# Ordering the vector engine's first read of each hidden layer by its own issue order in a three-layer compressed interaction kernel with hand-placed semaphores

A Trainium2 kernel in raw Bass, reviewed for correctness before it was run.

## The reference

~~~python
import numpy as np
import jax
import jax.numpy as jnp
def _softmax(x, axis=-1):
    return jax.nn.softmax(x, axis=axis)
def _gelu(x):
    return jax.nn.gelu(x, approximate=True)
def _silu(x):
    return jax.nn.silu(x)
def _sigmoid(x):
    return jax.nn.sigmoid(x)
def _layernorm(x, axis=-1, eps=1e-05):
    m = jnp.mean(x, axis=axis, keepdims=True)
    v = jnp.var(x, axis=axis, keepdims=True)
    return (x - m) / jnp.sqrt(v + eps)
def _scatter_add(tgt, idx, src, axis=0):
    return tgt.at[idx].add(src)
def _segment_sum(src, seg, n):
    return jax.ops.segment_sum(src, seg, n)
kernel_name = 'mk_rec_standalone_d1_rec_r8_55eb64'
def setup_inputs(seed: int=0):
    np.random.seed(seed)
    _w = jnp.asarray
    def _rec_inputs():
        import jax
        import jax.numpy as jnp
        _rk = jax.random.key(seed)
        r_x = -0.000849101 + 1.0004 * jax.random.normal(jax.random.fold_in(_rk, 1), (512, 39, 16), jnp.float32)
        return r_x
    r_x = _rec_inputs()
    def _L0_rec_setup():
        import jax, jax.numpy as jnp
        import numpy as np
        LAYER_SIZES = [128, 128, 128]
        F0 = 39
        D = 16
        B = 256
        key = jax.random.key(seed)
        ks = jax.random.split(key, 4)
        field_nums = [F0, LAYER_SIZES[0] // 2, LAYER_SIZES[1] // 2]
        x = jax.random.normal(ks[0], (B, F0, D), dtype=jnp.float32)
        W0 = jax.random.normal(ks[1], (F0 * field_nums[0], LAYER_SIZES[0]), dtype=jnp.float32) * 0.05
        W1 = jax.random.normal(ks[2], (F0 * field_nums[1], LAYER_SIZES[1]), dtype=jnp.float32) * 0.05
        W2 = jax.random.normal(ks[3], (F0 * field_nums[2], LAYER_SIZES[2]), dtype=jnp.float32) * 0.05
        b0 = jnp.zeros((LAYER_SIZES[0],), jnp.float32)
        b1 = jnp.zeros((LAYER_SIZES[1],), jnp.float32)
        b2 = jnp.zeros((LAYER_SIZES[2],), jnp.float32)
        return {'x': x, 'W0': W0, 'W1': W1, 'W2': W2, 'b0': b0, 'b1': b1, 'b2': b2}
    _L0_rec_all = _L0_rec_setup()
    _L0_rec_in = {k: v for k, v in _L0_rec_all.items() if k in ('W0', 'W1', 'W2', 'b0', 'b1', 'b2')}
    del _L0_rec_all
    return {'r_x': r_x, 'L0_rec_W0': _L0_rec_in['W0'], 'L0_rec_W1': _L0_rec_in['W1'], 'L0_rec_W2': _L0_rec_in['W2'], 'L0_rec_b0': _L0_rec_in['b0'], 'L0_rec_b1': _L0_rec_in['b1'], 'L0_rec_b2': _L0_rec_in['b2']}
def reference(r_x, L0_rec_W0, L0_rec_W1, L0_rec_W2, L0_rec_b0, L0_rec_b1, L0_rec_b2):
    import jax
    import jax.numpy as jnp
    def _L0_rec_ref(x, W0, W1, W2, b0, b1, b2):
        import jax, jax.numpy as jnp
        import numpy as np
        LAYER_SIZES = [128, 128, 128]
        F0 = 39
        D = 16
        B = 256
        Ws = [W0, W1, W2]
        bs = [b0, b1, b2]
        h = x
        outs = []
        n_layers = len(LAYER_SIZES)
        for i, S in enumerate(LAYER_SIZES):
            Fk = h.shape[1]
            Wr = Ws[i].reshape(F0, Fk, S)
            out = jax.nn.relu(jnp.einsum('bfd,bgd,fgs->bsd', x, h, Wr) + bs[i][None, :, None])
            if i != n_layers - 1:
                h, direct = (out[:, :S // 2], out[:, S // 2:])
            else:
                direct = out
            outs.append(direct)
        result = jnp.concatenate(outs, axis=1)
        return jnp.sum(result, axis=-1)
    y = _L0_rec_ref(r_x, L0_rec_W0, L0_rec_W1, L0_rec_W2, L0_rec_b0, L0_rec_b1, L0_rec_b2)
    return y
_drawn_inputs = setup_inputs
def setup_inputs(seed=0):
    import zlib
    import numpy as np
    out = dict(_drawn_inputs(seed))
    spreads = {'L0_rec_b0': (0.0, 0.308), 'L0_rec_b1': (0.0, 0.481), 'L0_rec_b2': (0.0, 0.486)}
    factors = {}
    for name, (base, spread) in spreads.items():
        noise = np.random.default_rng([zlib.crc32(name.encode()), seed]).standard_normal(out[name].shape)
        drawn = base * np.exp(spread * noise) if base else spread * noise
        out[name] = jnp.asarray(drawn.astype(out[name].dtype))
    for name, factor in factors.items():
        out[name] = (out[name] * factor).astype(out[name].dtype)
    return out
~~~

## The kernel before

This version failed with a data race:

~~~text
PsumBankConflict: PSUM bank conflict (core 0): DVE READ(h1) and the earlier Activation WRITE(h1) both use PSUM bank 4, partitions 0-31, and nothing orders them: the earlier instruction is Activation instruction #16 and engine DVE is only synchronized with Activation instructions through #11. Two engines may not access one 2048-byte PSUM bank within the same 32-partition quadrant at the same time, reads included and whether or not their bytes overlap (here partitions 0-63 on Activation and 0-127 on DVE): the bank is one single-ported RAM per partition and the hardware does not arbitrate. On trn2 the NEFF runs to completion and NRT reports TRAINIUM_NC_ERROR_TYPE_PSUM_COLLISION (NRT_EXEC_COMPLETED_WITH_ERR, code 1004), a colliding read can return corrupted data and a colliding Activation or DVE write is mostly dropped; measured for every pairing of a PE write, an Activation read or write and a DVE read or write in one block, clean across quadrants and across banks. Order the two with a semaphore wait, or put them on different banks. (neuron-cc's scheduler fences such pairs, in a pass concourse does not run; Tile serializes the accesses to each PSUM bank.)
Prior Instruction I-3654 : ACT Activation wait:S[split_used]>=3 out=[dt.float32@h1_set:[[512, 64], [1, 512]]] in=[dt.float32@acc1_set+32768:[[512, 64], [1, 512]], dt.float32@bias_set+193:[[3, 64], [1, 1]], 1, 0] func=ActivationFunctionType.Relu  update:S[h1_ready]++1
[cut]
~~~

~~~python
from contextlib import ExitStack
import concourse.bass as bass
from concourse import mybir
F32 = mybir.dt.float32
F32R = mybir.dt.float32r
ALU = mybir.AluOpType
ACT = mybir.ActivationFunctionType
AX_X = mybir.AxisListType.X
FIELDS = 39
DIM = 16
BATCH = 512
SIZE = 128
HALF = SIZE // 2
COLS = BATCH * DIM
N = 512
BLOCKS = COLS // N
PAIRS = BLOCKS // 2
LOOP = 4
assert LOOP % 2 == 0 and (BLOCKS - 4) % LOOP == 0
BB = N // DIM
T0 = -(-FIELDS * (FIELDS - 1) // 2 // 128) + 1
LOW_WEIGHTS = 64
SQUARE_FIELD = [*range(FIELDS), *range(LOW_WEIGHTS - FIELDS), *range(FIELDS), *range(LOW_WEIGHTS - FIELDS, FIELDS)]
T12 = -(-FIELDS // 2)
G = 2
TILES = (T0, T12, T12)
KINDS = ("VPWS", "PWPWPPVPPV", "PPWPVPPWPV")
G12 = len(KINDS[1])
SCHEDULE = "111112100122221001212222"
ORDER_0 = "00W 01W 02W 03W 11W 13W 10W 12W 16W 14W 15P 17W 18P 19V"
ORDER_1 = ("00W 01W 02W 22W 27W 20W 21P 10P 11W 12V 23P 03S 13W 14P 24V 15P 16V 25P 17P 18P 19V "
           "26P 28P 29V")
PRODUCTS_0 = "00W 01W 02W 03W 11W 13W 10W 12W 15P 16W 14W 18P 17W 19V"
PRODUCTS_1 = ("00W 01W 02W 21P 22W 27W 20W 10P 11W 12V 23P 03S 13W 14P 24V 15P 16V 25P 17P 18P 19V "
              "26P 28P 29V")
SPLIT2_AT_1 = 0
UNDER1_AT, UNDER2_AT = (0, 11), (1, 5)
WHOLE_RING, RAW_RING, HI_RING, LO_RING = 4, 4, 6, 4
V_LAG = 2
WARM = 12
XREP_AT = 5
SQUARE_AT = 9
SQUARE_LOW_AT = 12
RELU0_AT = 21
RELU1_AT = 0
RELU2_AT = 3
SUM1_AT = 7
SUM2_AT = 8
assert KINDS[1][-1] == KINDS[2][-1] == "V"
def steps(schedule):
    seen, full = [0, 0, 0], []
    for c in schedule:
        layer = int(c)
        full.append((layer, seen[layer], KINDS[layer][seen[layer]]))
        seen[layer] += 1
    assert seen == [len(k) for k in KINDS]
    return full
STEP = steps(SCHEDULE)
BEGIN = {-1: [(0, g, "W") for g in range(len(KINDS[0]))],
         0: [(int(e[0]), int(e[1]), e[2]) for e in ORDER_0.split()],
         1: [(int(e[0]), int(e[1]), e[2]) for e in ORDER_1.split()]}
def turns(j):
    if j == 0 or j == 1:
        names = (ORDER_0, ORDER_1)[j].split()
        return [names.index(e) for e in (PRODUCTS_0, PRODUCTS_1)[j].split()]
    return range(len(order(j)))
def order(j):
    if isinstance(j, int):
        return [e for e in BEGIN.get(j, STEP) if 0 <= j + (1, 0, -1)[e[0]] < BLOCKS]
    return STEP
def before(kinds, j, pos):
    here = sum(e[2] in kinds for e in order(j)[:pos])
    if isinstance(j, int):
        return here + sum(e[2] in kinds for i in range(-1, j) for e in order(i))
    return before(kinds, 3, 0) + (j - 3) * sum(e[2] in kinds for e in STEP) + here
def first_of(j, layer):
    return next(g for l, g, _ in order(j) if l == layer)
def tiles_of(layer, g):
    return range(G * g, min(G * g + G, TILES[layer]))
def rows_of(layer, t):
    if layer == 0:
        return 128 if t < T0 - 1 else len(SQUARE_FIELD)
    return 128
def row_fields():
    fields = [f for f in range(FIELDS) for _ in range(3)]
    return fields + list(range(128 - len(fields)))
def pair_places():
    fields = row_fields()
    room = [[(p, t) for t in range(T0 - 1) for p in range(128) if fields[p] == f] for f in range(FIELDS)]
    held = [[] for _ in range(FIELDS)]
    def put(pair, tried):
        for f in pair:
            if f not in tried:
                tried.add(f)
                if len(held[f]) < len(room[f]):
                    held[f].append(pair)
                    return True
                for other in list(held[f]):
                    if put(other, tried):
                        held[f].remove(other)
                        held[f].append(pair)
                        return True
        return False
    for a in range(FIELDS):
        for b in range(a + 1, FIELDS):
            assert put((a, b), set())
    return [(p, t, f, pair[0] + pair[1] - f) for f in range(FIELDS) for (p, t), pair in zip(room[f], held[f])]
def weight_places():
    place, n = {}, {"split": 0, "whole": 0}
    for layer, g, kind in sorted(STEP):
        for t in tiles_of(layer, g):
            if kind != "W":
                place[layer, t] = n["split"]
                n["split"] += 1
            elif layer:
                place[layer, t] = n["whole"]
                n["whole"] += 1
            else:
                place[layer, t] = t
    return place, n["split"], n["whole"]
PLACE, N_SPLIT, N_WHOLE = weight_places()
SPLIT_TILES = [[t for l, g, k in sorted(STEP) if l == layer and k != "W" for t in tiles_of(l, g)]
               for layer in range(3)]
SPLIT_FROM = [PLACE[layer, ts[0]] for layer, ts in enumerate(SPLIT_TILES)]
SPLIT_COUNT = [len(ts) for ts in SPLIT_TILES]
SPLIT0 = [(PLACE[0, tiles_of(0, g)[0]], tiles_of(0, g)) for g, k in enumerate(KINDS[0]) if k != "W"]
WHOLE_FROM = [None] + [min(PLACE[layer, t] for g, k in enumerate(KINDS[layer]) if k == "W" for t in tiles_of(layer, g))
                       for layer in (1, 2)]
FOLD = (range(0, G), range(G, 2 * G), range(2 * G, T0))
assert sorted(e[:2] for e in BEGIN[1]) == sorted(e[:2] for e in STEP)
assert sorted(e[:2] for e in BEGIN[0]) == sorted(e[:2] for e in STEP if e[0] < 2)
assert len(SPLIT0) > 0 and SPLIT_COUNT[1] <= 16 and SPLIT_COUNT[2] <= 16
def cin(nc, x, x0, w0a, w0b, w0c, w1, w2, w1_whole, w2_whole, b, out):
    with ExitStack() as ctx:
        def sb(name, shape, dt=F32):
            return ctx.enter_context(nc.sbuf_tensor(name, shape, dt))
        def psum(name, shape):
            return ctx.enter_context(nc.psum_tensor(name, shape, F32))
        def sem(name):
            return ctx.enter_context(nc.semaphore(name))
        w0_tail = sb("w0_tail", [128, T0 - 2 * G, SIZE])
        w_whole = sb("w_whole", [128, N_WHOLE, SIZE])
        w_hi = sb("w_hi", [128, N_SPLIT, SIZE], F32R)
        w_lo = sb("w_lo", [128, N_SPLIT, SIZE], F32R)
        bias = sb("bias", [128, 3])
        xfirst = sb("xfirst", [128, 1 + T0, N])
        xshift = xfirst[:, 1:1 + T0, :]
        xwide = sb("xwide", [128, 2, T12, N])
        z_whole = sb("z_whole", [128, WHOLE_RING, G, N])
        z_raw = sb("z_raw", [128, RAW_RING, G, N])
        z_hi = sb("z_hi", [128, HI_RING, G, N], F32R)
        z_lo = sb("z_lo", [128, LO_RING, G, N], F32R)
        squares = sb("squares", [128, N], F32R)
        direct = sb("direct", [128, 2, N])
        last = sb("last", [128, N])
        sums01 = sb("sums01", [128, BATCH])
        sums2 = sb("sums2", [128, BATCH])
        acc = [psum(f"acc{l}", [128, N]) for l in range(3)]
        h = [psum("h0", [128, N]), psum("h1", [128, N])]
        xrep_psum = psum("xrep_psum", [128, N])
        z_psum = psum("z_psum", [128, G, N])
        stage = [None, xwide[:, 1, T12 - 4:T12, :].rearrange("p a (b s) -> p (a b) s", s=SIZE),
                 xwide[:, 1, T12 - 8:T12 - 4, :].rearrange("p a (b s) -> p (a b) s", s=SIZE)]
        xsecond = xwide[:, 1, 0:1 + T0, :]
        w0_head = sums2[:].rearrange("p (t s) -> p t s", s=SIZE)
        zeros = z_hi[:, HI_RING - 1, 0, :]
        w0_parts = z_raw[:].rearrange("p a g n -> p (a g n)")
        w0_part = [w0_parts[:, 2 * ts[0] * SIZE:2 * (ts[-1] + 1) * SIZE].rearrange("p (e t s) -> p e t s", e=2, s=SIZE)
                   for ts in FOLD]
        w0_in = [sem(f"w0_in{k}") for k in range(len(FOLD))]
        w0_folded = sem("w0_folded")
        w_staged = [None, sem("w1_staged"), sem("w2_staged")]
        w_whole_in = [None, sem("w1_whole_in"), sem("w2_whole_in")]
        w_hi_made = sem("w_hi_made")
        w_lo_made = sem("w_lo_made")
        w0_third_made = sem("w0_third_made")
        w1_lo_made = sem("w1_lo_made")
        w2_lo_made = sem("w2_lo_made")
        bias_in = sem("bias_in")
        xfirst_in = sem("xfirst_in")
        xlast_in = sem("xlast_in")
        xfirst_head_in = [sem("xfirst_head_in0"), sem("xfirst_head_in1")]
        xsecond_in = [sem(f"xsecond_in{g}") for g in range(3)]
        xw_in = [[sem(f"xw_in{p}_{g}") for g in range(G12)] for p in range(2)]
        made = {k: sem(f"z_made_{k}") for k in "WPV"}
        hi_made = sem("hi_made")
        lo_made = {"P": sem("lo_made_P"), "V": sem("lo_made_V")}
        square_x_in = sem("square_x_in")
        square_made = sem("square_made")
        square_lo_made = sem("square_lo_made")
        square_used = sem("square_used")
        whole_used = sem("whole_used")
        split_used = sem("split_used")
        xrep_ready = sem("xrep_ready")
        h_ready = [sem("h0_ready"), sem("h1_ready")]
        acc_read = [sem(f"acc_read{l}") for l in range(3)]
        summed = sem("summed")
        zero_set = sem("zero_set")
        zeros_made = sem("zeros_made")
        out_sent = sem("out_sent")
        def step_of(pair, par):
            return 2 * pair + 1 + par
        def slot(kinds, pair, par, pos, ring):
            j = step_of(pair, par)
            return before(kinds, j if isinstance(j, int) else 3 + par, pos) % ring
        for kinds, ring in (("W", WHOLE_RING), ("P", RAW_RING), ("PV", HI_RING), ("PV", LO_RING)):
            assert LOOP * sum(e[2] in kinds for e in STEP) % ring == 0
        def w0_of(ts):
            first, tensor = (0, w0_head) if ts[-1] < 2 * G else (2 * G, w0_tail)
            return tensor[:, ts[0] - first:ts[-1] + 1 - first, :]
        def has_squares(j):
            return not isinstance(j, int) or (0, len(KINDS[0]) - 1, "S") in order(j)
        def place_of(j, layer):
            return [e[:2] for e in order(j)].index((layer, len(KINDS[layer]) - 1))
        def made_all(j, layer):
            at = max(i for i, e in enumerate(order(j)) if e[0] == layer and e[2] != "S")
            kind = order(j)[at][2]
            return made[kind], before(kind, j, at) + 1
        def ready(eng, semaphore, value):
            if not isinstance(value, int) or value > 0:
                eng.wait_ge(semaphore, value)
        def take(eng, z, hi, lo, layer, g):
            n = len(tiles_of(layer, g))
            return eng.tensor_tensor(lo[:, 0:n, :], z[:, 0:n, :], hi[:, 0:n, :].bitcast(F32), ALU.subtract)
        block = ctx.enter_context(nc.Block())
        @block.sync
        def _(sp):
            def load_first(j, landed, slots=range(1 + T0), tile=xfirst):
                src = bass.AP(x0.tensor, x0.offset + 128 * (1 + T0) * N * j + N * slots[0],
                              [[(1 + T0) * N, 128], [1, len(slots) * N]])
                sp.dma_start(tile[:, slots[0]:slots[-1] + 1, :], src).then_inc(landed, 16)
            def load_wide(j, half, g):
                src = bass.AP(x.tensor, x.offset + 128 * T12 * N * j + 128 * G * N * g, [[G * N, 128], [1, G * N]])
                sp.dma_start(xwide[:, half, G * g:G * (g + 1), :], src).then_inc(xw_in[half][g], 16)
            def refill(pair, par):
                j = step_of(pair, par)
                for pos, (layer, g, kind) in enumerate(order(j)):
                    if layer == 0 and g == len(KINDS[0]) - 1 and not (isinstance(j, int) and j + 2 >= BLOCKS):
                        sp.wait_ge(*made_all(j, 0))
                        load_first(j + 2, xfirst_in, range(0, T0))
                        if kind == "S":
                            sp.wait_ge(square_lo_made, before("S", j, pos) + 1)
                        load_first(j + 2, square_x_in, range(T0, 1 + T0))
                    if layer == 2 and not (isinstance(j, int) and j + 1 >= BLOCKS):
                        sp.wait_ge(made[kind], before(kind, j, pos) + 1)
                        load_wide(j + 1, par, g)
            load_first(0, xfirst_head_in[0], range(0, 1 + G))
            sp.dma_start(w0_part[0], w0a).then_inc(w0_in[0], 16)
            sp.dma_start(w0_part[1], w0b).then_inc(w0_in[1], 16)
            load_first(0, xfirst_head_in[1], range(1 + G, 1 + 2 * G))
            sp.dma_start(w0_part[2], w0c).then_inc(w0_in[2], 16)
            sp.dma_start(bias[:], b).then_inc(bias_in, 16)
            load_first(0, xfirst_in, range(1 + 2 * G, T0))
            load_first(0, xlast_in, range(T0, 1 + T0))
            load_first(1, xsecond_in[0], range(0, 1 + G), xsecond)
            load_first(1, xsecond_in[1], range(1 + G, 1 + 2 * G), xsecond)
            load_first(1, xsecond_in[2], range(1 + 2 * G, 1 + T0), xsecond)
            wide = [order(0)[pos][1] for pos in turns(0) if order(0)[pos][0] == 1]
            load_wide(0, 0, wide[0])
            sp.dma_start(w_whole[:, 0:WHOLE_FROM[2], :], w1_whole).then_inc(w_whole_in[1], 16)
            load_wide(0, 0, wide[1])
            sp.dma_start(stage[1][:, 0:SPLIT_COUNT[1], :], w1).then_inc(w_staged[1], 16)
            for g in wide[2:]:
                load_wide(0, 0, g)
            sp.wait_ge(*made_all(-1, 0))
            load_first(2, xfirst_head_in[0], range(0, 1 + G))
            sp.dma_start(stage[2][:, 0:SPLIT_COUNT[2], :], w2).then_inc(w_staged[2], 16)
            load_first(2, xfirst_head_in[1], range(1 + G, 1 + 2 * G))
            load_first(2, xfirst_in, range(1 + 2 * G, T0))
            load_first(2, square_x_in, range(T0, 1 + T0))
            sp.dma_start(w_whole[:, WHOLE_FROM[2]:N_WHOLE, :], w2_whole).then_inc(w_whole_in[2], 16)
            sp.wait_ge(*made_all(0, 0))
            for g in range(G12 - 4):
                load_wide(1, 1, g)
            sp.wait_ge(w1_lo_made, 2)
            sp.wait_ge(whole_used, before("W", 1, 0))
            for g in range(G12 - 2, G12):
                load_wide(1, 1, g)
            sp.wait_ge(w2_lo_made, 2)
            sp.wait_ge(whole_used, before("W", 1, 6))
            for g in range(G12 - 4, G12 - 2):
                load_wide(1, 1, g)
            for par in range(2):
                refill(0, par)
            with sp.Fori(1, PAIRS - 2) as pair:
                for par in range(2):
                    refill(pair, par)
            for par in range(2):
                refill(PAIRS - 2, par)
            done = BATCH - BB
            sp.wait_ge(summed, 2 * BLOCKS - 1)
            sp.dma_start(out[0:HALF, :], sums01[HALF:SIZE, :]).then_inc(out_sent, 16)
            sp.dma_start(out[HALF:SIZE, :], sums01[0:HALF, :]).then_inc(out_sent, 16)
            sp.dma_start(out[SIZE:2 * SIZE, 0:done], sums2[:, 0:done]).then_inc(out_sent, 16)
            sp.wait_ge(summed, 2 * BLOCKS + 1)
            sp.dma_start(out[SIZE:2 * SIZE, done:BATCH], sums2[:, done:BATCH]).then_inc(out_sent, 16)
            sp.wait_ge(out_sent, 64)
        @block.vector
        def _(dve):
            def products(pair, par, pos):
                j = step_of(pair, par)
                layer, g, kind = order(j)[pos]
                if kind == "S":
                    return
                n = len(tiles_of(layer, g))
                rows = rows_of(layer, G * g)
                if layer == 0:
                    if isinstance(j, int) and j == -1:
                        if g < len(xfirst_head_in):
                            dve.wait_ge(xfirst_head_in[g], 16)
                        elif g == len(xfirst_head_in):
                            dve.wait_ge(xfirst_in, 16)
                        else:
                            dve.wait_ge(xlast_in, 16)
                    elif isinstance(j, int) and j == 0:
                        if g < len(xsecond_in):
                            dve.wait_ge(xsecond_in[g], 16)
                    elif isinstance(j, int) and j == 1:
                        if g == 0:
                            dve.wait_ge(xrep_ready, 1)
                        if g < len(xfirst_head_in):
                            dve.wait_ge(xfirst_head_in[g], 32)
                        elif g == len(xfirst_head_in):
                            dve.wait_ge(xfirst_in, 32)
                    elif g == 0:
                        dve.wait_ge(xrep_ready, j)
                        dve.wait_ge(xfirst_in, 16 * (j + 1))
                    if isinstance(j, int) and j < 1:
                        tile = xfirst if j < 0 else xsecond
                        in0 = tile[0:rows, 0:1, :].to_broadcast([rows, n, N])
                        in1 = tile[0:rows, 1 + G * g:1 + G * g + n, :]
                    else:
                        in0 = xrep_psum[0:rows, None, :].to_broadcast([rows, n, N])
                        in1 = xshift[0:rows, G * g:G * g + n, :]
                    if g == len(KINDS[0]) - 1:
                        in0 = in1
                elif layer == 1:
                    if g == first_of(j, 1):
                        dve.wait_ge(h_ready[0], 2 * (j + 1))
                    dve.wait_ge(xw_in[1 - par % 2][g], 16 * (pair + par // 2 + par % 2 + 1))
                    in0 = h[0][:, None, :].to_broadcast([128, n, N])
                    in1 = xwide[:, 1 - par % 2, G * g:G * g + n, :]
                else:
                    if g == first_of(j, 2):
                        dve.wait_ge(h_ready[1], 2 * j)
                    in0 = h[1][:, None, :].to_broadcast([128, n, N])
                    in1 = xwide[:, par % 2, G * g:G * g + n, :]
                number = before(kind, j, pos)
                if kind == "W":
                    ready(dve, whole_used, number - WHOLE_RING + 1)
                    dst = z_whole[0:rows, slot("W", pair, par, pos, WHOLE_RING), 0:n, :]
                elif kind == "P":
                    ready(dve, lo_made["P"], number - RAW_RING + 1)
                    dst = z_raw[0:rows, slot("P", pair, par, pos, RAW_RING), 0:n, :]
                else:
                    ready(dve, lo_made["V"], number)
                    dst = z_psum[0:rows, 0:n, :]
                nc.vector.tensor_tensor(dst, in0, in1, ALU.mult).then_inc(made[kind], 1)
            def subtract(pair, par, pos):
                j = step_of(pair, par)
                layer, g, _ = order(j)[pos]
                number = before("PV", j, pos)
                dve.wait_ge(hi_made, number + 1)
                ready(dve, split_used, number - LO_RING + 1)
                take(nc.vector, z_psum,
                     z_hi[:, slot("PV", pair, par, pos, HI_RING)],
                     z_lo[:, slot("PV", pair, par, pos, LO_RING)], layer, g).then_inc(lo_made["V"], 1)
            def sum_direct(j, half):
                dve.wait_ge(acc_read[1], j + 1)
                nc.vector.tensor_reduce(sums01[:, bass.ds(BB * j, BB)],
                                        direct[:, half, :].rearrange("p (b d) -> p b d", d=DIM),
                                        AX_X, ALU.add).then_inc(summed, 1)
            def sum_last(j):
                dve.wait_ge(acc_read[2], j + 1)
                nc.vector.tensor_reduce(sums2[:, bass.ds(BB * j, BB)],
                                        last[:].rearrange("p (b d) -> p b d", d=DIM),
                                        AX_X, ALU.add).then_inc(summed, 1)
            def sum_last_half(k):
                dve.wait_ge(acc_read[2], BLOCKS + k)
                first = BB * (BLOCKS - 1) + BB // 2 * k
                nc.vector.tensor_reduce(sums2[:, first:first + BB // 2],
                                        last[:, N // 2 * k:N // 2 * (k + 1)].rearrange("p (b d) -> p b d", d=DIM),
                                        AX_X, ALU.add).then_inc(summed, 1)
            def step(pair, par):
                j = step_of(pair, par)
                late = []
                if (not isinstance(j, int) or j > 1) and order(j - 1)[-1][2] == "V":
                    late.append((V_LAG - 1, *((pair, par - 1) if par else (pair - LOOP // 2, LOOP - 1)), len(order(j - 1)) - 1))
                for pos in turns(j) if isinstance(j, int) else range(len(order(j))):
                    kind = order(j)[pos][2]
                    while late and (kind == "V" or pos > late[0][0]):
                        subtract(*late.pop(0)[1:])
                    if isinstance(j, int) and (j, pos) == UNDER1_AT:
                        split_under(1, w1_lo_made, len(SPLIT0) + 1)
                    if isinstance(j, int) and (j, pos) == UNDER2_AT:
                        split_under(2, w2_lo_made, len(SPLIT0) + 2)
                    if pos == SUM1_AT and not (isinstance(j, int) and j < 1):
                        sum_direct(j - 1, par % 2)
                    if pos == SUM2_AT and not (isinstance(j, int) and j < 2):
                        sum_last(j - 2)
                    products(pair, par, pos)
                    if kind == "V":
                        late.append((pos + V_LAG, pair, par, pos))
                kept = order(j)[-1][2] == "V" and not (isinstance(j, int) and j == 0)
                for p in late[:-1] if kept else late:
                    subtract(*p[1:])
            def split_under(layer, made_low, hi_count):
                under, n = slice(HALF, 128), SPLIT_COUNT[layer] - 1
                dve.wait_ge(w_hi_made, hi_count)
                nc.vector.tensor_tensor(w_hi[under, SPLIT_FROM[layer] + n, :], stage[layer][under, n, :],
                                        w_hi[under, SPLIT_FROM[layer] + n, :].bitcast(F32),
                                        ALU.subtract).then_inc(made_low, 1)
            def fold(k):
                ts = FOLD[k]
                dve.wait_ge(w0_in[k], 16)
                nc.vector.tensor_tensor(w0_of(ts), w0_part[k][:, 0], w0_part[k][:, 1], ALU.add).then_inc(w0_folded, 1)
            zero = z_whole[:, WHOLE_RING - 1, 0, :]
            nc.vector.memset(zero, 0.0).then_inc(zero_set, 1)
            dve.wait_ge(zero_set, 1)
            nc.vector.tensor_copy(zeros, zero).then_inc(zeros_made, 1)
            dve.wait_ge(zeros_made, 1)
            products(-1, 0, 0)
            fold(0)
            fold(1)
            products(-1, 0, 1)
            fold(2)
            for pos in range(2, len(order(-1))):
                products(-1, 0, pos)
            a, third = SPLIT0[-1][0], slice(LOW_WEIGHTS, LOW_WEIGHTS + FIELDS)
            dve.wait_ge(w_hi_made, len(SPLIT0))
            nc.vector.tensor_tensor(w_hi[third, a, :], w0_of([T0 - 1])[third, 0, :], w_hi[third, a, :].bitcast(F32),
                                    ALU.subtract).then_inc(w0_third_made, 1)
            step(-1, 1)
            for par in range(2):
                step(0, par)
            with dve.Fori(0, (BLOCKS - 4) // LOOP) as turn:
                for par in range(LOOP):
                    step(LOOP // 2 * turn + 1, par)
            for par in range(2):
                step(PAIRS - 1, par)
            subtract(PAIRS - 1, 1, len(order(BLOCKS)) - 1)
            for k in range(2):
                sum_last_half(k)
        @block.gpsimd
        def _(pool):
            def subtract(pair, par, pos):
                j = step_of(pair, par)
                layer, g, _ = order(j)[pos]
                number = before("PV", j, pos)
                if has_squares(j) and not any(e[2] == "P" for e in order(j)[SQUARE_LOW_AT:pos]) and pos >= SQUARE_LOW_AT:
                    pool.wait_ge(square_lo_made, before("S", j, place_of(j, 0)) + 1)
                pool.wait_ge(hi_made, number + 1)
                ready(pool, split_used, number - LO_RING + 1)
                take(nc.gpsimd, z_raw[:, slot("P", pair, par, pos, RAW_RING)],
                     z_hi[:, slot("PV", pair, par, pos, HI_RING)],
                     z_lo[:, slot("PV", pair, par, pos, LO_RING)], layer, g).then_inc(lo_made["P"], 1)
            def square_low(j):
                n = before("S", j, place_of(j, 0))
                pool.wait_ge(lo_made["P"], before("P", j, SQUARE_LOW_AT))
                pool.wait_ge(square_made, 2 * n + 2)
                nc.gpsimd.tensor_tensor(squares[0:FIELDS, :], xshift[0:FIELDS, T0 - 1, :],
                                        squares[0:FIELDS, :].bitcast(F32), ALU.subtract).then_inc(square_lo_made, 1)
            def step(pair, par):
                j = step_of(pair, par)
                for pos, (layer, g, kind) in enumerate(order(j)):
                    if isinstance(j, int) and j == 1 and pos == SPLIT2_AT_1:
                        split_layer(2, len(SPLIT0) + 2).then_inc(w2_lo_made, 1)
                    if pos == SQUARE_LOW_AT and has_squares(j):
                        square_low(j)
                    if kind == "P":
                        subtract(pair, par, pos)
            def split(raw, a, n, rows, hi_count):
                pool.wait_ge(w_hi_made, hi_count)
                return nc.gpsimd.tensor_tensor(w_lo[0:rows, a:a + n, :], raw, w_hi[0:rows, a:a + n, :].bitcast(F32),
                                               ALU.subtract)
            def split_layer(layer, hi_count):
                n = SPLIT_COUNT[layer] - 1
                return split(stage[layer][:, 0:n, :], SPLIT_FROM[layer], n, 128, hi_count)
            for i, (a, ts) in enumerate(SPLIT0[:-1]):
                split(w0_of(ts), a, len(ts), 128, i + 1).then_inc(w_lo_made, 1)
            split_layer(1, len(SPLIT0) + 1).then_inc(w1_lo_made, 1)
            step(-1, 1)
            for par in range(2):
                step(0, par)
            with pool.Fori(0, (BLOCKS - 4) // LOOP) as turn:
                for par in range(LOOP):
                    step(LOOP // 2 * turn + 1, par)
            for par in range(2):
                step(PAIRS - 1, par)
        @block.tensor
        def _(pe):
            def contract(pair, par, pos):
                j = step_of(pair, par)
                layer, g, kind = order(j)[pos]
                ts = tiles_of(layer, g)
                last_g = g == len(KINDS[layer]) - 1
                first_g = g == first_of(j, layer)
                bank = layer
                if isinstance(j, int) and (layer, j) in ((0, 0), (2, BLOCKS)):
                    bank = 2 - layer
                dst = acc[bank][:, :]
                number = before(kind, j, pos)
                def matmul(w, z, t, first, final):
                    rows = rows_of(layer, t)
                    if w is None:
                        weights = w0_of([t])[0:rows, 0, :]
                    else:
                        weights = w[0:rows, PLACE[layer, t] - (SPLIT_FROM[layer] if w is stage[layer] else 0), :]
                    return nc.tensor.matmul(dst, weights, z[0:rows, t - G * g, :],
                                            start=first and first_g and t == G * g,
                                            stop=final and t == TILES[layer] - 1)
                stacked = ts[-1] if layer and last_g else None
                if first_g:
                    if isinstance(j, int) and (layer, j) == (2, 1):
                        pe.wait_ge(acc_read[0], 2)
                    if isinstance(j, int) and layer == 0 and j < 2:
                        ready(pe, acc_read[0], j)
                    elif isinstance(j, int) and (layer, j) == (2, BLOCKS):
                        pe.wait_ge(acc_read[0], BLOCKS)
                    else:
                        ready(pe, acc_read[layer], j + (1, 0, -1)[layer])
                if kind == "W":
                    pe.wait_ge(made["W"], number + 1)
                    z = z_whole[:, slot("W", pair, par, pos, WHOLE_RING)]
                    w = None if layer == 0 else w_whole
                    if layer and isinstance(j, int) and j == layer - 1 and g == first_of(j, layer):
                        pe.wait_ge(w_whole_in[layer], 16)
                    if layer and KINDS[layer][g] != "W":
                        pe.wait_ge(w_staged[layer], 16)
                        w = stage[layer]
                    for t in ts:
                        mm = matmul(w, z, t, True, True)
                    mm.then_inc(whole_used, 1)
                    return
                if isinstance(j, int) and layer == 0 and j in (1, 2):
                    pe.wait_ge(w_lo_made, len(SPLIT0) - 1)
                    pe.wait_ge(w0_third_made, 1)
                if isinstance(j, int) and (layer, j) == (1, 0):
                    pe.wait_ge(w1_lo_made, 2)
                if isinstance(j, int) and (layer, j) == (2, 1):
                    pe.wait_ge(w2_lo_made, 2)
                if kind == "S":
                    pe.wait_ge(square_lo_made, number + 1)
                    matmul(w_hi, squares[:, None, :], ts[0], True, True).then_inc(square_used, 1)
                    return
                pe.wait_ge(hi_made, before("PV", j, pos) + 1)
                hi = z_hi[:, slot("PV", pair, par, pos, HI_RING)]
                for t in ts:
                    matmul(w_hi, hi, t, True, False)
                for t in ts:
                    if t != stacked:
                        matmul(w_lo, hi, t, False, False)
                pe.wait_ge(lo_made[kind], number + 1)
                lo = z_lo[:, slot("PV", pair, par, pos, LO_RING)]
                for t in ts:
                    mm = matmul(w_hi, lo, t, False, True)
                mm.then_inc(split_used, 1)
            def step(pair, par):
                for pos in range(len(order(step_of(pair, par)))):
                    contract(pair, par, pos)
            pe.wait_ge(zeros_made, 1)
            for _ in range(WARM):
                nc.tensor.matmul(acc[2][:, :], zeros[:, 0:SIZE], zeros, start=True, stop=True)
            for pos in range(len(order(-1))):
                if pos < len(FOLD):
                    pe.wait_ge(w0_folded, pos + 1)
                contract(-1, 0, pos)
            step(-1, 1)
            for par in range(2):
                step(0, par)
            with pe.Fori(0, (BLOCKS - 4) // LOOP) as turn:
                for par in range(LOOP):
                    step(LOOP // 2 * turn + 1, par)
            for par in range(2):
                step(PAIRS - 1, par)
        @block.scalar
        def _(act):
            def high_part(pair, par, pos):
                j = step_of(pair, par)
                layer, g, kind = order(j)[pos]
                n = len(tiles_of(layer, g))
                rows = rows_of(layer, G * g)
                act.wait_ge(made[kind], before(kind, j, pos) + 1)
                ready(act, split_used, before("PV", j, pos) - HI_RING + 1)
                if kind == "P":
                    src = z_raw[0:rows, slot("P", pair, par, pos, RAW_RING), 0:n, :]
                else:
                    src = z_psum[0:rows, 0:n, :]
                nc.scalar.copy(z_hi[0:rows, slot("PV", pair, par, pos, HI_RING), 0:n, :], src).then_inc(hi_made, 1)
            def relu(dst, src, layer, rows):
                return nc.scalar.activation(dst, src, ACT.Relu, bias=bias[rows, layer:layer + 1])
            def wait_acc(layer, j):
                at = place_of(j, layer)
                if order(j)[at][2] == "W":
                    act.wait_ge(whole_used, before("W", j, at) + 1)
                elif order(j)[at][2] == "S":
                    act.wait_ge(square_used, before("S", j, at) + 1)
                else:
                    act.wait_ge(split_used, before("PV", j, at) + 1)
            def copy_xrep(j):
                if isinstance(j, int) and j == 1:
                    act.wait_ge(xfirst_head_in[0], 32)
                else:
                    act.wait_ge(xfirst_in, 16 * (j + 1))
                if not isinstance(j, int) or j > 1:
                    act.wait_ge(*made_all(j - 1, 0))
                nc.scalar.copy(xrep_psum[:], xfirst[:, 0, :]).then_inc(xrep_ready, 1)
            def square(j):
                n, rows = before("S", j, place_of(j, 0)), len(SQUARE_FIELD)
                act.wait_ge(square_x_in, 16 * (n + 1))
                ready(act, square_used, n)
                nc.scalar.activation(squares[0:rows, :], xshift[0:rows, T0 - 1, :], ACT.Square).then_inc(square_made, 1)
            def square_whole(j):
                act.wait_ge(square_made, 2 * before("S", j, place_of(j, 0)) + 1)
                nc.scalar.activation(xshift[0:FIELDS, T0 - 1, :], xshift[0:FIELDS, T0 - 1, :],
                                     ACT.Square).then_inc(square_made, 1)
            def relu0(j, half):
                wait_acc(0, j)
                if not isinstance(j, int) or j >= 0:
                    act.wait_ge(*made_all(j, 1))
                a = acc[2 if isinstance(j, int) and j == 0 else 0]
                relu(h[0][0:HALF, :], a[0:HALF, :], 0, slice(0, HALF)).then_inc(h_ready[0], 1)
                relu(h[0][HALF:, :], a[0:HALF, :], 0, slice(0, HALF)).then_inc(h_ready[0], 1)
                relu(direct[HALF:, half, :], a[HALF:, :], 0, slice(HALF, SIZE)).then_inc(acc_read[0], 1)
            def relu1(j, half):
                wait_acc(1, j - 1)
                if not isinstance(j, int) or j > 1:
                    act.wait_ge(*made_all(j - 1, 2))
                a = acc[1]
                relu(h[1][0:HALF, :], a[HALF:, :], 1, slice(HALF, SIZE)).then_inc(h_ready[1], 1)
                relu(h[1][HALF:, :], a[HALF:, :], 1, slice(HALF, SIZE)).then_inc(h_ready[1], 1)
                relu(direct[0:HALF, half, :], a[0:HALF, :], 1, slice(0, HALF)).then_inc(acc_read[1], 1)
            def relu2(j):
                wait_acc(2, j - 1)
                relu(last[:], acc[2][:, :], 2, slice(0, SIZE)).then_inc(acc_read[2], 1)
            def relu2_half(k):
                cols = slice(N // 2 * k, N // 2 * (k + 1))
                wait_acc(2, BLOCKS)
                relu(last[:, cols], acc[0][:, cols], 2, slice(0, SIZE)).then_inc(acc_read[2], 1)
            def step(pair, par):
                j = step_of(pair, par)
                def has(low, high):
                    return not isinstance(j, int) or low <= j <= high
                for pos, (layer, g, kind) in enumerate(order(j)):
                    if pos == XREP_AT and has(2, BLOCKS - 2):
                        copy_xrep(j)
                    if pos == SQUARE_AT and has(1, BLOCKS - 2):
                        square(j)
                    if pos == SQUARE_AT + 1 and has(1, BLOCKS - 2):
                        square_whole(j)
                    if pos == RELU0_AT and has(1, BLOCKS - 2):
                        relu0(j, par % 2)
                    if isinstance(j, int) and j == 1 and pos == SPLIT2_AT_1:
                        split_layer(2)
                    if pos == RELU1_AT and has(1, BLOCKS):
                        relu1(j, par % 2)
                    if pos == RELU2_AT and has(2, BLOCKS):
                        relu2(j)
                    if kind in "PV":
                        high_part(pair, par, pos)
                if isinstance(j, int) and j == 0:
                    copy_xrep(1)
                    relu0(j, par % 2)
            def split(raw, a, n, rows):
                nc.scalar.copy(w_hi[0:rows, a:a + n, :], raw).then_inc(w_hi_made, 1)
            def split_layer(layer):
                act.wait_ge(w_staged[layer], 16)
                split(stage[layer][:, 0:SPLIT_COUNT[layer], :], SPLIT_FROM[layer], SPLIT_COUNT[layer], 128)
            act.wait_ge(w0_folded, len(FOLD))
            for a, ts in SPLIT0:
                split(w0_of(ts), a, len(ts), 128)
            act.wait_ge(bias_in, 16)
            relu0(-1, 0)
            split_layer(1)
            step(-1, 1)
            for par in range(2):
                step(0, par)
            with act.Fori(0, (BLOCKS - 4) // LOOP) as turn:
                for par in range(LOOP):
                    step(LOOP // 2 * turn + 1, par)
            for par in range(2):
                step(PAIRS - 1, par)
            for k in range(2):
                relu2_half(k)
def kernel(r_x, L0_rec_W0, L0_rec_W1, L0_rec_W2, L0_rec_b0, L0_rec_b1, L0_rec_b2):
    import numpy as np
    import concourse.bacc as bacc
    from concourse.bass_utils import run_bass_kernel_spmd
    x = np.asarray(r_x).transpose(1, 0, 2).reshape(FIELDS, BLOCKS, N).transpose(1, 0, 2)
    w0 = np.asarray(L0_rec_W0).reshape(FIELDS, FIELDS, SIZE)
    w0a = np.zeros((128, T0, SIZE), np.float32)
    w0b = np.zeros((128, T0, SIZE), np.float32)
    x0 = np.zeros((BLOCKS, 128, 1 + T0, N), np.float32)
    x0[:, :, 0] = x[:, row_fields()]
    for p, t, own, other in pair_places():
        x0[:, p, 1 + t] = x[:, other]
        w0a[p, t] = w0[own, other]
        w0b[p, t] = w0[other, own]
    for p, f in enumerate(SQUARE_FIELD):
        x0[0 if p < FIELDS else 2:, p, T0] = x[0 if p < FIELDS else 2:, f]
        w0a[p, T0 - 1] = w0[f, f]
    pairs = [(t, T12 + t if t < T12 - 1 else t) for t in range(T12)]
    def tiled(w):
        w = w.reshape(FIELDS, HALF, SIZE)
        return w[pairs].reshape(T12, 128, SIZE).transpose(1, 0, 2)
    def some(w, layer, whole):
        return w[:, [t for g, k in enumerate(KINDS[layer]) if (k == "W") == whole for t in tiles_of(layer, g)]]
    def swapped(w):
        return np.concatenate([w[..., HALF:], w[..., :HALF]], axis=-1)
    w1 = tiled(swapped(np.asarray(L0_rec_W1)))
    w2 = tiled(np.asarray(L0_rec_W2))
    arrays = {
        "x": np.repeat(x[:, pairs].reshape(BLOCKS, G12, G, 2, N).transpose(0, 1, 3, 2, 4), HALF, axis=2),
        "x0": x0,
        **{name: np.stack([w0a[:, ts[0]:ts[-1] + 1], w0b[:, ts[0]:ts[-1] + 1]], axis=1)
           for name, ts in zip(("w0a", "w0b", "w0c"), FOLD)},
        "w1": some(w1, 1, False),
        "w2": some(w2, 2, False),
        "w1_whole": some(w1, 1, True),
        "w2_whole": some(w2, 2, True),
        "b": np.stack([np.asarray(L0_rec_b0), swapped(np.asarray(L0_rec_b1)), np.asarray(L0_rec_b2)], axis=1),
    }
    arrays = {k: np.ascontiguousarray(v) for k, v in arrays.items()}
    nc = bacc.Bacc("TRN2", target_bir_lowering=False, num_devices=1,
                   dynamic_dma_scratch_size=1024)
    args = [nc.dram_tensor(k, v.shape, F32, kind="ExternalInput").ap() for k, v in arrays.items()]
    out = nc.dram_tensor("out", (2 * SIZE, BATCH), F32, kind="ExternalOutput").ap()
    cin(nc, *args, out)
    r = run_bass_kernel_spmd(nc, [arrays], core_ids=[0])
    return np.ascontiguousarray(r.results[0]["out"].T)
~~~

## The change

The kernel pipelines three interaction layers over 16 blocks of 512 columns. PE, ACT, DVE, Pool and the DMA queue each walk a shared schedule, but in steps 0 and 1 DVE issues its products in a separate order. The change adds `first_made`, which finds the first product of a layer in DVE's order, and puts the `h_ready` waits there. `turns` now tests for an integer step itself, so DVE can call it for symbolic loop steps too.

~~~diff
--- before.py
+++ after.py
@@ -59,9 +59,9 @@
 BEGIN = {-1: [(0, g, "W") for g in range(len(KINDS[0]))],
          0: [(int(e[0]), int(e[1]), e[2]) for e in ORDER_0.split()],
          1: [(int(e[0]), int(e[1]), e[2]) for e in ORDER_1.split()]}
 def turns(j):
-    if j == 0 or j == 1:
+    if isinstance(j, int) and j in (0, 1):
         names = (ORDER_0, ORDER_1)[j].split()
         return [names.index(e) for e in (PRODUCTS_0, PRODUCTS_1)[j].split()]
     return range(len(order(j)))
 def order(j):
@@ -74,8 +74,10 @@
         return here + sum(e[2] in kinds for i in range(-1, j) for e in order(i))
     return before(kinds, 3, 0) + (j - 3) * sum(e[2] in kinds for e in STEP) + here
 def first_of(j, layer):
     return next(g for l, g, _ in order(j) if l == layer)
+def first_made(j, layer):
+    return next(order(j)[pos][1] for pos in turns(j) if order(j)[pos][0] == layer)
 def tiles_of(layer, g):
     return range(G * g, min(G * g + G, TILES[layer]))
 def rows_of(layer, t):
     if layer == 0:
@@ -334,15 +336,15 @@
                         in1 = xshift[0:rows, G * g:G * g + n, :]
                     if g == len(KINDS[0]) - 1:
                         in0 = in1
                 elif layer == 1:
-                    if g == first_of(j, 1):
+                    if g == first_made(j, 1):
                         dve.wait_ge(h_ready[0], 2 * (j + 1))
                     dve.wait_ge(xw_in[1 - par % 2][g], 16 * (pair + par // 2 + par % 2 + 1))
                     in0 = h[0][:, None, :].to_broadcast([128, n, N])
                     in1 = xwide[:, 1 - par % 2, G * g:G * g + n, :]
                 else:
-                    if g == first_of(j, 2):
+                    if g == first_made(j, 2):
                         dve.wait_ge(h_ready[1], 2 * j)
                     in0 = h[1][:, None, :].to_broadcast([128, n, N])
                     in1 = xwide[:, par % 2, G * g:G * g + n, :]
                 number = before(kind, j, pos)
@@ -385,9 +387,9 @@
                 j = step_of(pair, par)
                 late = []
                 if (not isinstance(j, int) or j > 1) and order(j - 1)[-1][2] == "V":
                     late.append((V_LAG - 1, *((pair, par - 1) if par else (pair - LOOP // 2, LOOP - 1)), len(order(j - 1)) - 1))
-                for pos in turns(j) if isinstance(j, int) else range(len(order(j))):
+                for pos in turns(j):
                     kind = order(j)[pos][2]
                     while late and (kind == "V" or pos > late[0][0]):
                         subtract(*late.pop(0)[1:])
                     if isinstance(j, int) and (j, pos) == UNDER1_AT:
~~~

## The check

The check is the build for the chip, then a run in the instruction-level simulator with its race detector on. The run must end, and the outputs must be finite and agree with the reference within bounds. The ways it can end:

A. it passes
B. a data race: two accesses to the same memory (SBUF, PSUM or DRAM) that nothing orders, a PSUM bank conflict among them
C. a semaphore race: a wait that different increments can meet, or an increment or clear that is not ordered with a wait and can change what the wait sees
D. deadlock or hang: instructions wait on each other for ever, whether the build finds the cycle, the simulator stops, or the run times out
E. NaN or inf turns up in an output or on the way
F. wrong values: finite, but they differ from the reference by more than the check allows
G. a read of memory that was never written or still holds another tile's data, or an access out of bounds
H. the build refuses the kernel: no space, an operand or instruction that the hardware rules do not allow, or a check of the builder such as low-precision accumulation
I. the chip stops the program with an error

## The review, before the run

**The reported conflict.** In step 1 `PRODUCTS_1` starts layer 2 with `21P`, while `ORDER_1` starts it with `22W`. `first_of(1, 2)` is 2, so `21P` read h1 with no wait. `turns(1)` begins 0, 1, 2, 6, 3, 4, 5, 7, so `first_made(1, 2)` is 1. `dve.wait_ge(h_ready[1], 2 * j)` now asks for 2 before `21P`, and both halves of `relu1(1)` have then finished. `first_made(0, 1)` is 1 and `first_made(1, 1)` is 0, the same as before.

**Can the earlier wait deadlock?** This place deserves the least trust.
- `relu1(1)` needs split_used >= 3, which is `19V` of step 0. Step 0 keeps no late subtract, so DVE has already made its low part.
- ACT runs `split_layer(2)` first. That needs only `w_staged[2]`, loaded after `made_all(-1, 0)`.
- Neither depends on `21P` or on anything DVE issues later.

**Numbering under two orders.** Within each kind, `PRODUCTS_0` and `PRODUCTS_1` keep the sequence of `ORDER_0` and `ORDER_1`. `made` counts and ring slots from `before` therefore still match. PE keeps `first_of` for its start flags, which is right because PE walks `order(j)`.

**Step 1 rings.**
- W runs 15 to 22. `22W` needs whole_used >= 15 and `20W` needs >= 17, all met by earlier PE work.
- Split products run 3 to 17. DVE's subtract of `24V` needs split_used >= 5, that of `16V` needs >= 7, and that of `19V` needs >= 11. Each count is reached without a later DVE instruction.
- `29V` carries into step 2. Its subtract comes before position 2's product, and `relu2(2)` then sees split_used 18.

**PSUM banks.**
- h1: `relu1(2)` waits `made_all(1, 2)`, V >= 6, and `29V` is the sixth V and DVE's last turn. Safe.
- h0: `relu0(1)` waits V >= 5, the last layer 1 product; DVE's step 2 waits h_ready[0] >= 6. Safe.
- acc[2]: `22W` waits acc_read[0] >= 2, after `relu0(0)` has read that bank. Layer 2 of step 16 uses acc[0] after acc_read[0] >= 16. Safe.
- xrep_psum: `copy_xrep(j)` waits `made_all(j - 1, 0)`, and DVE waits `xrep_ready`. Safe.
- z_psum: a V product waits for every earlier V subtract, and each subtract waits `hi_made`. Safe.

**Aliased SBUF.**
- stage[2] is overwritten after w2_lo_made >= 2 and whole_used >= 15 + 6 = 21, which includes `20W`, its only raw reader on PE.
- stage[1] needs w1_lo_made >= 2 and whole_used >= 15.
- xsecond is reused after `made_all(0, 0)`.
- sums2 holds `w0_head`. Its first overwrite follows acc_read[2] >= 1, hence after `29V` of step 1 and PE's `00W` and `01W`.
- The zeros slot of z_hi is rewritten at split product 5, after ACT has synchronized with PE past the warm-up.

**Loads.** For xfirst_in, block 3 brings the count to 48, as step 2 expects, and the last wait is 240 = 15 loads. square_x_in reaches 16 × 14. xw_in in step 2 asks for 32 on half 0, from blocks 0 and 2. In `refill`, slot 7 is loaded only after `square_lo_made`.

**Loop and tail.** Ring periods divide: 20 by 4, 52 by 4, 72 by 6 and 4. `turns` on a symbolic step gives a plain range over STEP. `summed` reaches 31, then 33; acc_read[2] reaches 17. `direct` and `last` are rewritten only after a DVE instruction that follows their sums.

**Numerics.** High and low parts, the stacked tile 19, the squares rows and the swapped W1 halves agree with the output row order. The change touches no arithmetic.

Chances: A 87%, B 5%, C 1%, D 3%, E 0.5%, F 2%, G 0.5%, H 0.7%, I 0.3%.

Forecast: A

## The result

The version passed the check. It also gave the right result on a Trainium2 chip.

## Why

**h1 in step 1, the place that failed before.** ACT writes h1 in `relu1`, as two instructions that each add 1 to `h_ready[1]`. DVE reads it in the layer 2 products.

In step 1 DVE follows `PRODUCTS_1`, where `21P` comes before `22W`. `ORDER_1` has `22W`, `27W` and `20W` ahead of `21P`. `first_of(1, 2)` returns 2, so the earlier version put its wait at `22W`, and `21P` read h1 one product too early.

The earlier run decides this. The printed writer waits for `split_used` >= 3. That is `wait_acc(1, 0)`: `15P`, `18P` and `19V` are split products 0, 1 and 2. The writer is therefore the first half of `relu1(1)`. The DVE reader is cut from the report, but `21P` is the only h1 read ahead of the old wait.

`turns(1)` starts 0, 1, 2, 6, so `first_made(1, 2)` is 1. `if g == first_made(j, 2):` now places `dve.wait_ge(h_ready[1], 2 * j)` before `21P`. Later layer 2 products of the step follow it on DVE. A wait for only 1 would cover partitions 0–63 and leave the second half open (not run).

**No cycle from the earlier wait.** In code order, DVE waits at turn 3 of step 1. ACT holds the increments at position 0 of step 1, after `split_layer(2)`.
- `split_layer(2)` needs `w_staged[2]`. The SP queue issues that load behind `made_all(-1, 0)` and ahead of its wait on `made_all(0, 0)`.
- `relu1(1)` needs PE to finish `19V` of step 0. PE needs `w1_lo_made` >= 2, one from Pool and one from `split_under(1, w1_lo_made, len(SPLIT0) + 1)`, which DVE reaches in step 0.
- The low part of `19V` is also made in step 0, because `kept` excludes `j == 0`.

If `kept` had covered step 0, nothing in step 1 would have subtracted `19V`, since the carry needs `j > 1`. `relu1(1)` and `21P` would then hang (not run).

**h1 reuse.** `relu1(2)` waits for `made_all(1, 2)`, which is `made["V"]` >= 6. `29V` is the sixth V product and the last DVE turn of step 1, so every h1 read is behind it. A DVE order that issued a layer 2 product of another kind after `29V` would make that count too weak (not run).

**Counts under two orders.** `before` always counts along `order(j)`, while DVE walks `turns(j)`. They agree because each kind keeps its sequence: W in step 1 is 00, 01, 02, 22, 27, 20, 11, 13 in both strings, and P and V also match. Ring slots go by `pos` and match in any DVE order, but swapping two products of one kind could let a consumer's `made` count be met by the other product, before its own slot is written (not run).

**PE keeps `first_of`.** `start=first and first_g and t == G * g` must follow PE's own order. Had it moved to `first_made`, `start` in step 1 would fall on `21P`, after `22W`, `27W` and `20W`. By the Trainium skill's PSUM page that clears the written bits of the bank, and the start matmul itself would overwrite the sums of those three (not run).

**Symbolic steps.** `turns` now tests `isinstance(j, int) and j in (0, 1)`, so a loop step gets `range(len(order(j)))`. There `first_made` equals `first_of`.

**What is not settled.** The two runs differ in both edits together. They show that the new version is clean, and the old report ties the failure to h1. They do not show whether the symbolic guard was needed, or what the earlier wait costs in time.

## On a chip

The simulator's race detector judges declared ordering. The Trainium skill's PSUM page says the hardware does not arbitrate bank accesses and that a colliding read can return wrong data near the edge of an overlap even with no error raised, so real timing and the rounding of the float32r parts were open until the chip run. That run gave the right result; nothing printed says how many times or with how many seeds it was repeated.

## The review in hindsight

The review forecast A and was right. The deciding step was "`turns(1)` begins 0, 1, 2, 6, 3, 4, 5, 7, so `first_made(1, 2)` is 1." It computed the DVE order from the strings instead of trusting the helper's name. It then asked whether the earlier wait could close a cycle, and noted that ACT runs `split_layer(2)` first and that neither it nor `relu1(1)` depends on `21P`.

The check that "within each kind, `PRODUCTS_0` and `PRODUCTS_1` keep the sequence" mattered just as much, since every `made` count rests on it. So did the remark that PE keeps `first_of`.

One link was short. For `19V` the review gave only "DVE has already made its low part". PE also needs `w1_lo_made` >= 2, half of it from DVE's `split_under` at position 11 of step 0. That lies before step 1, so the conclusion stands, but the deadlock argument needed the line.

## What to carry to other kernels

When one engine issues work in a different order from the shared schedule, tie each first-use wait on that engine to its own issue order; the earlier version failed because one product ran ahead of the wait. Leave helpers that serve another engine, such as an accumulation start flag, on that engine's order. After moving a wait earlier, list everything its increment depends on and confirm that none of it is issued later by the waiting engine.
